# A change to a kernel

A Trainium2 kernel in raw Bass. Each change is traced through the code before it is run; then its result is given, and at the end why.

## The inputs

From the reference program:

~~~python
kernel_name = 'mk_gnn_ffn_d1_gnn_r8_b8a4d5'
~~~

The reference program's inputs, by name, type and shape:

~~~text
x: float32 [1250, 768]
src: int32 [41250]
dst: int32 [41250]
L0_gnn_W1: float32 [768, 768]
L0_gnn_att_src1: float32 [768]
L0_gnn_att_dst1: float32 [768]
L0_gnn_b1: float32 [768]
L0_gnn_W2: float32 [768, 768]
L0_gnn_att_src2: float32 [768]
L0_gnn_att_dst2: float32 [768]
L0_gnn_b2: float32 [768]
L0_ffn_Wqkv: float32 [768, 2304]
L0_ffn_Wproj: float32 [768, 768]
L0_ffn_Wrouter: float32 [768, 8]
L0_ffn_W1: float32 [8, 768, 384]
L0_ffn_W2: float32 [8, 384, 768]
L0_ffn_ln1_g: float32 [768]
L0_ffn_ln1_b: float32 [768]
L0_ffn_ln2_g: float32 [768]
L0_ffn_ln2_b: float32 [768]
~~~

## The kernel

This version passes the check below. Parts that the changes do not touch are left out, as marked.

~~~python
import numpy as np
import concourse.bass as bass
from concourse import mybir
from contextlib import ExitStack
N = 1250
P = 125
T = N // P
D = 768
KD = D // 128
HALF = D // 2
EDGES = 41250
H = 12
HD = D // H
# ... lines 14 to 19 left out
CHUNKS = [(0, 418), (418, 416), (834, 416)]
GQ = 250
NG = N // GQ
UNITS = NG * T // 2
RING = 5
LAG = 3
BANK = 512
# ... lines 27 to 33 left out
class Order:
    def __init__(self, eng, sem):
        self.eng, self.sem, self.base, self.turn, self.n = eng, sem, 0, 0, 0
# ... lines 37 to 39 left out
    def wait(self):
        self.eng.wait_ge(self.sem, self.turn + (self.base + self.n))
# ... lines 42 to 46 left out
def build(nc, x, src, dst, gw1, gas1, gad1, gb1, gw2, gas2, gad2, gb2,
# ... lines 48 to 59 left out
    def put(name, shape, dt, at=None):
        n = int(np.prod(shape[1:])) * size[dt]
        n = (n + 31) // 32 * 32
        if at is None:
# ... lines 64 to 117 left out
    XT = FREE
# ... lines 119 to 121 left out
    val = put("val", [P, H // 2, T, 128], f32, at=VAT)
    HEADS = put.end
    outt = put("outt", [128, H // 2, T * 128], f32, at=VAT)
# ... lines 125 to 128 left out
    raw = put("raw", [128, 2, N], f32, at=put.end)
# ... lines 130 to 132 left out
    prob = put("prob", [P, 3, 2 * GQ], f32, at=put.end)
    prhi = put("prhi", [P, RING, 2 * GQ], f32r, at=put.end)
    prlo = put("prlo", [P, RING, 2 * GQ], f32r, at=put.end)
    vhi = put("vhi", [P, 2, T, 128], f32r, at=put.end)
    vlo = put("vlo", [P, 2, T, HD], f32r, at=put.end)
    rz = put("rz", [HD, 2, GQ], f32, at=put.end)
# ... lines 139 to 144 left out
    wphi = put("wphi", [128, KD, D], f32r, at=XT)
    wplo = put("wplo", [128, KD, D], f32r, at=put.end)
    oxhi = put("oxhi", [128, 2, D - 18], f32r, at=put.end)
    oxlo = put("oxlo", [128, 2, D - 18], f32r, at=put.end)
    wpst = put("wpst", [128, 2, D], f32, at=put.end)
# ... lines 150 to 168 left out
    gel = put("gel", [128, 3, CHUNKS[0][1]], f32, at=put.end)
# ... lines 170 to 174 left out
    top8 = put("top8", [P, T, 8], f32, at=put.end)
    ix8 = put("ix8", [P, T, 8], u32, at=put.end)
    ixf = put("ixf", [P, T, 2], f32, at=put.end)
    iota8 = put("iota8", [P, NE], f32, at=put.end)
    hot = put("hot", [P, 2, T, NE], f32, at=put.end)
    gcol = put("gcol", [P, T, 4], f32, at=put.end)
    ctx = ExitStack()
    with ctx:
        ps = ctx.enter_context(nc.psum_tensor("ps", [128, 8 * BANK], f32))
        sems = {}
        def sem(name):
            if name not in sems:
                sems[name] = ctx.enter_context(nc.semaphore(name))
            return sems[name]
        def bank(b, rows=128, cols=BANK):
            return ps[0:rows, b * BANK:b * BANK + cols]
        def two(b, rows, cols):
            return ps[0:rows, b * BANK:(b + 2) * BANK].rearrange("p (a c) -> p a c", a=2)[:, :, 0:cols]
        def halves(ap):
            return ap.rearrange("p (a c) -> p a c", a=2)
        ENGINES = ("tensor", "vector", "scalar", "gpsimd", "sync")
        def alone(eng):
            eng.sem_inc(sem("passed"), 1)
        def leave(eng, name):
            eng.drain().then_inc(sem(f"left_{name}"), 1)
        def enter(eng, name, phase, others=ENGINES):
            for o in others:
                if o != name:
                    eng.wait_ge(sem(f"left_{o}"), phase)
        def three(pe, o, lhi, llo, rhi, rlo, start, stop):
            pe.matmul(o, lhi, rhi, start=start, stop=False)
            pe.matmul(o, llo, rhi, start=False, stop=False)
            return pe.matmul(o, lhi, rlo, start=False, stop=stop)
        def load_split_sp(sp, n, dram, stage):
            for k in range(KD):
# ... lines 210 to 221 stand in the diff
        def gemm_pe(pe, n, source, ready, hi, lo, whi_, wlo_):
            def transposes(t, u):
                if source is None:
                    return
                ready(t, u)
                pe.wait_ge(sem("tile_lo"), t + (T * n + 1))
                tile = source(t, u)
                for k in range(KD):
                    last = pe.transpose(ps[:, (2 * u + k // 3) * BANK + k % 3 * P:(2 * u + k // 3) * BANK + (k % 3 + 1) * P],
                                        tile[:, k * 128:(k + 1) * 128], ident[0:P, 0:P])
                last.then_inc(sem("tile_raw"), 1)
            def product(t, u):
                pe.wait_ge(sem("tile_lo"), t + (T * n + 3))
                pe.wait_ge(sem("tile_yfree"), t + (T * n + 1))
                for h in range(2):
                    for k in range(KD):
                        last = three(pe, bank(4 + 2 * u + h, P, HALF), hi[:, u, k * P:(k + 1) * P],
                                     lo[:, u, k * P:(k + 1) * P], whi_[:, k, h * HALF:(h + 1) * HALF],
                                     wlo_[:, k, h * HALF:(h + 1) * HALF], k == 0, k == KD - 1)
                last.then_inc(sem("tile_y"), 1)
            transposes(0, 0)
            with pe.Fori(0, T // 2 - 1) as i:
                transposes(2 * i + 1, 1)
                product(2 * i, 0)
                transposes(2 * i + 2, 0)
                product(2 * i + 1, 1)
            transposes(T - 1, 1)
            product(T - 2, 0)
            product(T - 1, 1)
        def gemm_hi(act, n, hi, t, u):
            act.wait_ge(sem("tile_raw"), t + (T * n + 3))
            act.wait_ge(sem("tile_y"), t + (T * n + 1))
            act.activation(halves(hi[:, u, :]), two(2 * u, 128, 3 * P), ACT.Copy).then_inc(sem("tile_hi"), 1)
        def gemm_lo(dve, n, hi, lo, t, u):
            dve.wait_ge(sem("tile_hi"), t + (T * n + 1))
            dve.tensor_tensor(halves(lo[:, u, :]), two(2 * u, 128, 3 * P), halves(hi[:, u, :]).bitcast(f32),
                              ALU.subtract).then_inc(sem("tile_lo"), 1)
# ... lines 259 to 264 left out
        def scores_dve(dve, n, i, u):
# ... lines 266 to 273 left out
            dve.tensor_tensor(halves(hlo[:, ds(t, 1), :].rearrange("p o d -> p (o d)")), y,
                              halves(hhi[:, ds(t, 1), :].rearrange("p o d -> p (o d)")).bitcast(f32), ALU.subtract)\
                .then_inc(sem("tile_yfree"), 1)
        def scores_act(act, n, i, u):
            t = 2 * i + u
            act.wait_ge(sem("tile_y"), t + (T * n + 3))
            act.activation(halves(hhi[:, ds(t, 1), :].rearrange("p o d -> p (o d)")), two(4 + 2 * u, P, HALF), ACT.Copy)\
# ... lines 281 to 313 left out
        def agg_pe(pe, n):
            pe.wait_ge(sem("agg_diag"), n + 1)
            for b, c in ((0, 500), (1, 500), (2, 250)):
                last = pe.matmul(bank(b, P, c), ones[:, :], lg2[:, 0, 500 * b:500 * b + c], start=True, stop=True)
            last.then_inc(sem("agg_esb_raw"), 1)
            def transposes(t, u):
                pe.wait_ge(sem("agg_w"), t + (T * n + 1))
                pe.wait_ge(sem("agg_lo"), t + (T * n + 1))
                for s in range(T):
                    at = (s // 4) * BANK + s % 4 * P
                    last = pe.transpose(ps[0:P, at:at + P], lg2[:, u, s * P:(s + 1) * P], ident[0:P, 0:P])
                last.then_inc(sem("agg_raw"), 1)
            def sums(t, u):
                pe.wait_ge(sem("agg_lo"), t + (T * n + 2))
                pe.wait_ge(sem("agg_read"), t + (T * n + 1))
                for h in range(2):
                    for s in range(T):
                        last = three(pe, bank(3 + 2 * u + h, P, HALF), pthi[:, u, s * P:(s + 1) * P],
# ... lines 332 to 343 left out
        def agg_pool(pool, n, extra=None):
            pool.wait_ge(sem("agg_esb"), 2 * n + 2)
            def candidates(t):
                pool.wait_ge(sem("agg_maxed"), t + (T * n + 1))
                alone(pool)
                pool.tensor_tensor(cand[:, :], esb[:, :], far[:, ds(t, 1), :].rearrange("p o n -> p (o n)"),
                                   ALU.subtract).then_inc(sem("agg_cand"), 1)
# ... lines 351 to 360 left out
        def agg_act(act, n, extra=None):
            act.wait_ge(sem("agg_esb_raw"), n + 1)
            act.activation(halves(esb[:, 0:1000]), two(0, P, 500), ACT.Copy).then_inc(sem("agg_esb"), 1)
            act.activation(esb[:, 1000:N], bank(2, P, 250), ACT.Copy).then_inc(sem("agg_esb"), 1)
# ... lines 365 to 369 left out
            def step(t, u, more, done=None):
# ... lines 371 to 374 left out
                act.activation(halves(pthi[:, u, 0:1000]), two(0, P, 500), ACT.Copy).then_inc(sem("agg_hi"), 1)
                act.activation(pthi[:, u, 1000:N], bank(2, P, 250), ACT.Copy).then_inc(sem("agg_hi"), 1)
                if more:
                    sloped(t + 1, 1 - u)
                if done is not None and extra:
                    extra(done, 1 - u)
# ... lines 381 to 388 left out
        def agg_dve(dve, order, n, finish, finish_steps):
# ... lines 390 to 399 left out
                dve.wait_ge(sem("agg_sl"), t + (T * n + 1))
                dve.wait_ge(sem("agg_m"), t + (T * n + 1))
                dve.scalar_tensor_tensor(lg2[:, u, :], esb[:, :], ed[:, ds(t, 1)], lg2[:, u, :], ALU.add, ALU.max)\
                    .then_inc(sem("agg_l"), 1)
            def weigh(t, u):
                dve.wait_ge(sem("agg_e"), t + (T * n + 1))
                dve.scalar_tensor_tensor(lg2[:, u, :], lg2[:, u, :], 1.0,
                                         cnt[:, ds(t, 1), :].rearrange("p o n -> p (o n)"), ALU.mult, ALU.mult,
                                         accum_out=zsum[:, u, 4:5]).then_inc(sem("agg_w"), 1)
            def lower(t, u):
                dve.wait_ge(sem("agg_hi"), 2 * t + (2 * T * n + 2))
                dve.tensor_tensor(halves(ptlo[:, u, 0:1000]), two(0, P, 500), halves(pthi[:, u, 0:1000]).bitcast(f32), ALU.subtract)
                dve.tensor_tensor(ptlo[:, u, 1000:N], bank(2, P, 250), pthi[:, u, 1000:N].bitcast(f32), ALU.subtract)\
                    .then_inc(sem("agg_lo"), 1)
            def ending(t, u):
                dve.wait_ge(sem("agg_w"), t + (T * n + 1))
                order.did(dve.reciprocal(zsum[:, u, 5:6], zsum[:, u, 4:5]))
                dve.wait_ge(sem("agg_sum"), t + (T * n + 3))
                order.wait()
                finish(t, u)
            def step(t, u, more, done):
                leaky(t, u)
                if more:
                    maximum(t + 1, 1 - u)
                weigh(t, u)
                lower(t, u)
                if done is not None:
                    ending(done, 1 - u)
            maximum(0, 0)
            step(0, 0, True, None)
            with dve.Fori(0, T // 2 - 1) as i:
                order.loop(i, 2 * (2 + 1 + finish_steps))
                step(2 * i + 1, 1, True, 2 * i)
                step(2 * i + 2, 0, True, 2 * i + 1)
            order.end(T // 2 - 1)
# ... lines 435 to 446 stand in the diff
                for m in range(2):
# ... lines 448 to 453 stand in the diff
                        last.then_inc(sem("qk_raw"), 1)
                        if m == c == 0 and between:
                            between()
            def rough(p, e, t):
                if t == 0:
                    pe.wait_ge(sem("q_lo"), 2 * p + e + 1)
                    pe.wait_ge(sem("kst_set"), 2 * p + e + 1)
                    pe.wait_ge(sem("raw_set"), 6 * p + 6)
                    if e == 1:
                        pe.wait_ge(sem("m_set"), 4 * p + 2)
                else:
                    pe.wait_ge(sem("max"), 20 * p + 10 * e + t)
                for c, (a, b) in enumerate(((0, 512), (512, 1024), (1024, N))):
                    last = pe.matmul(bank(c, P, b - a), qst[:, e, t * P:(t + 1) * P],
                                     kst[:, e, a:b], start=True, stop=True)
                last.then_inc(sem("rough"), 1)
            def maxima(p, e):
                pe.wait_ge(sem("max"), 20 * p + 10 * e + T)
                for t in range(T):
                    at = (t // 4) * BANK + t % 4 * P
                    last = pe.transpose(ps[0:1, at:at + P], mcol[:, e, t:t + 1], ident[0:P, 0:P])
# ... lines 475 to 484 stand in the diff
                                     start=False, stop=True)
                last.then_inc(sem("st"), 1)
# ... lines 487 to 493 stand in the diff
                    pe.wait_ge(sem("v_set"), 2 * p + e + 1)
                b = (6 + (NG * e + g) % 2) * BANK
                for z in range(2):
                    kt = 2 * kp + z
                    hi, lo = prhi[:, r, z * GQ:(z + 1) * GQ], prlo[:, r, z * GQ:(z + 1) * GQ]
                    pe.matmul(ps[:, b:b + GQ], vhi[:, e, kt, :], hi, start=kt == 0, stop=False)
# ... lines 500 to 513 stand in the diff
                        maxima(*other)
            def tail(p, e):
                for j in range(UNITS - LAG, UNITS):
                    weighted(p, e, j)
# ... lines 518 to 534 stand in the diff
        def attention_act(act):
            def split_qk(p):
                act.wait_ge(sem("wq_in"), 32 * p + 32)
                if not isinstance(p, int):
# ... lines 539 to 551 stand in the diff
                act.wait_ge(sem("q_hi"), 2 * p + e + 1)
                act.activation(kst[64 - r:128 - r, e, :], raw[r:r + 64, 1, :], ACT.Copy).then_inc(sem("kst_set"), 1)
            def set_q(p, e):
                r = 64 * e
                act.activation(q2[r:r + 64, e, :], qst[r:r + 64, e, :].bitcast(f32), ACT.Copy).then_inc(sem("q2_set"), 1)
            def set_m(p, e):
                r = 64 * (1 - e)
                act.wait_ge(sem("m_raw"), 2 * p + e + 1)
                act.activation(halves(q2[r:r + 1, e, 0:1000]), two(0, 1, 500), ACT.Copy).then_inc(sem("m_set"), 1)
                act.activation(q2[r:r + 1, e, 1000:N], bank(2, 1, 250), ACT.Copy).then_inc(sem("m_set"), 1)
            def exps(p, e, between):
                for j in range(UNITS):
                    n = UNITS * e + j
# ... lines 565 to 588 stand in the diff
            set_k(0, 0)
            set_q(0, 0)
            set_m(0, 0)
# ... lines 592 to 597 stand in the diff
            dve.wait_ge(sem("heads_clear"), 1)
            def split(p, e, step):
                r = 64 * e
                if step == 0:
                    dve.wait_ge(sem("raw_set"), 6 * p + 6)
                    if not isinstance(p, int) or p > 0:
                        dve.wait_ge(sem("st"), PAIR * p + (UNITS * e - UNITS))
                    dve.tensor_copy(qst[r:r + 64, e, :], raw[r:r + 64, 0, :]).then_inc(sem("q_hi"), 1)
                elif step == 1:
                    dve.tensor_copy(kst[r:r + 64, e, :], raw[r:r + 64, 1, :]).then_inc(sem("k_hi"), 1)
                elif step == 2:
                    dve.wait_ge(sem("q_hi"), 2 * p + e + 1)
                    dve.tensor_tensor(qst[64 - r:128 - r, e, :], raw[r:r + 64, 0, :], qst[r:r + 64, e, :].bitcast(f32),
                                      ALU.subtract).then_inc(sem("q_lo"), 1)
                else:
                    dve.wait_ge(sem("k_hi"), 2 * p + e + 1)
                    dve.tensor_tensor(k2[r:r + 64, e, :], raw[r:r + 64, 1, :], kst[r:r + 64, e, :].bitcast(f32),
                                      ALU.subtract).then_inc(sem("qk_split"), 1)
# ... lines 616 to 626 stand in the diff
                if e == g == 0:
                    dve.wait_ge(sem("v_set"), 2 * p + 2)
                b = (6 + slot) * BANK
                order.did(dve.reciprocal(rz[:, slot, :], ps[HD:2 * HD, b:b + GQ]))
                order.wait()
                dve.tensor_tensor(outt[64 * e:64 * e + HD, ds(p, 1), g * GQ:(g + 1) * GQ].rearrange("c o q -> c (o q)"),
                                  ps[0:HD, b:b + GQ], rz[:, slot, :], ALU.mult).then_inc(sem("o_row"), 1)
            def head(p, e, other):
# ... lines 635 to 646 stand in the diff
            def pair(p, last):
                head(p, 0, (p, 1))
                head(p, 1, None if last else (p + 1, 0))
            for step in range(4):
                split(0, 0, step)
            for t in range(T):
                maximum(0, 0, t)
            with dve.Fori(0, H // 2 - 1) as p:
                order.loop(p, 2 * NG)
                pair(p, False)
            order.end(H // 2 - 1)
            pair(H // 2 - 1, True)
        def experts_pe(pe):
            def expert(e):
                pe.wait_ge(sem("w1_lo"), e + 2)
                for c, (at, n) in enumerate(CHUNKS):
                    for f in range(KF):
                        j = KF * c + f
                        pe.wait_ge(sem("gelu"), 9 * e + (j + 1))
                        for k in range(KD):
                            last = three(pe, bank(j % 3, 128, n), w1hi[:, k, f * 128:(f + 1) * 128],
                                         w1lo[:, k, f * 128:(f + 1) * 128], yhi[:, k, at:at + n],
                                         ylo[:, k, at:at + n], k == 0, k == KD - 1)
                        last.then_inc(sem("hid"), 1)
                pe.wait_ge(sem("w2_lo"), e + 2)
                for t in range(T):
                    u = t % 2
                    c = next(c for c, (at, n) in enumerate(CHUNKS) if (t + 1) * P <= at + n)
                    pe.wait_ge(sem("ht"), 9 * e + KF * (c + 1))
                    pe.wait_ge(sem("added"), T * e + (t + 1))
                    for h in range(2):
                        for f in range(KF):
                            last = three(pe, bank(3 + 2 * u + h, P, HALF), hthi[:, f, t * P:(t + 1) * P],
                                         htlo[:, f, t * P:(t + 1) * P], w2hi[:, f, h * HALF:(h + 1) * HALF],
                                         w2lo[:, f, h * HALF:(h + 1) * HALF], f == 0, f == KF - 1)
                    last.then_inc(sem("ey"), 1)
# ... lines 683 to 689 left out
        def _(sp):
# ... lines 691 to 729 left out
            def g2_rows(t, u, more):
                if more:
# ... lines 732 to 757 left out
            with sp.Fori(0, H // 2 - 1) as p:
                load_qk(p + 1)
            sp.wait_ge(sem("qk_raw"), 6 * (H // 2))
            load_split_sp(sp, 3, wproj, wpst)
# ... lines 762 to 796 left out
        def _(pool):
# ... lines 798 to 821 left out
            split_pool(pool, 0, wst, whi, wlo)
# ... lines 823 to 826 left out
            split_pool(pool, 1, wst, whi, wlo)
# ... lines 828 to 830 left out
            def affine(t, u):
                pool.wait_ge(sem("xn_normed"), t + 1)
                pool.tensor_tensor(xnb[:, u, :], xnb[:, u, :], lnrow[:, 0, :], ALU.mult).then_inc(sem("xn_scaled"), 1)
                pool.wait_ge(sem("xn_scaled"), t + 1)
                pool.tensor_tensor(xnb[:, u, :], xnb[:, u, :], lnrow[:, 1, :], ALU.add).then_inc(sem("xn_row"), 1)
            pool.wait_ge(sem("lnrow_in"), 32)
            agg_pool(pool, 1, affine)
            leave(pool, "gpsimd")
            enter(pool, "gpsimd", PH_G2)
            split_pool(pool, 2, wvst, wvhi, wvlo)
            pool.sem_inc(sem("v_copied"), 2)
            def whole(t, u):
                for part, tile, big in (("hi", vxhi, xthi), ("lo", vxlo, xtlo)):
                    if part == "hi":
                        pool.wait_ge(sem("tile_hi"), t + (2 * T + 1))
                    else:
                        pool.wait_ge(sem("tile_lo"), t + (2 * T + 3))
                    alone(pool)
                    last = pool.tensor_copy(big[:, :, ds(t * P, P)], tile[:, u, :].rearrange("p (k c) -> p k c", k=KD))
                last.then_inc(sem("v_copied"), 1)
            with pool.Fori(0, T // 2) as i:
                whole(2 * i, 0)
                whole(2 * i + 1, 1)
            leave(pool, "gpsimd")
            enter(pool, "gpsimd", PH_V)
            order.did(pool.memset(q2[:, :, :].bitcast(f32), 0.0))
            order.did(pool.memset(k2[:, :, :].bitcast(f32), 0.0))
            order.did(pool.memset(vhi[:, :, :, HD:].bitcast(f32), 1.0))
            order.wait()
            order.did(pool.memset(k2[64:65, 0, :].bitcast(f32), 1.0))
            order.did(pool.memset(k2[0:1, 1, :].bitcast(f32), 1.0))
            order.wait()
            pool.sem_inc(sem("heads_clear"), 1)
            pool.sem_inc(sem("wq_lo"), 1)
            def split_qk(p):
# ... lines 866 to 888 stand in the diff
            pool.wait_ge(sem("row2_in"), 32)
            def second(t, u, i):
                xt_ = xn2[:, ds(t, 1), :].rearrange("p o d -> p (o d)")
                at_ = acc[:, ds(t, 1), :].rearrange("p o d -> p (o d)")
                pool.wait_ge(sem("n2_normed"), t + 1)
                alone(pool)
                pool.tensor_tensor(xt_, xt_, row2[:, 0, :], ALU.mult).then_inc(sem("n2_scaled"), 1)
                pool.wait_ge(sem(f"x1r_in{u}"), 16 * i + 16)
                alone(pool)
                pool.tensor_tensor(at_, at_, x1in[:, u, :], ALU.add).then_inc(sem("x1r_free"), 1)
                pool.wait_ge(sem("n2_scaled"), t + 1)
                alone(pool)
                pool.tensor_tensor(xt_, xt_, row2[:, 1, :], ALU.add).then_inc(sem("n2_row"), 1)
            with pool.Fori(0, T // 2) as i:
                second(2 * i, 0, i)
                second(2 * i + 1, 1, i)
            leave(pool, "gpsimd")
            enter(pool, "gpsimd", PH_O)
            pool.sem_inc(sem("w1_lo"), 1)
            pool.sem_inc(sem("w2_lo"), 1)
            def split_w(n, e, st, hi, lo):
                pool.wait_ge(sem(f"{n}_hi"), e + 1)
                pool.tensor_tensor(lo[:, :, :], st[:, :, :], hi[:, :, :].bitcast(f32), ALU.subtract)\
                    .then_inc(sem(f"{n}_lo"), 1)
            split_w("w1", 0, w1st, w1hi, w1lo)
            leave(pool, "gpsimd")
            enter(pool, "gpsimd", PH_T, ("tensor", "vector", "scalar"))
            pool.iota(iota8[:, :], [[1, NE]], base=0, channel_multiplier=0, allow_small_or_imprecise_dtypes=True)\
                .then_inc(sem("iota8"), 1)
            leave(pool, "gpsimd")
            with pool.Fori(0, NE - 1) as e:
                split_w("w2", e, w2st, w2hi, w2lo)
                split_w("w1", e + 1, w1st, w1hi, w1lo)
            split_w("w2", NE - 1, w2st, w2hi, w2lo)
        @block.tensor
        def _(pe):
            pe.wait_ge(sem("consts"), 1)
            pe.wait_ge(sem("edges_f"), 1)
            for a in range(2):
                for c in range(3):
                    last = pe.transpose(ps[:, a * BANK + c * 128:a * BANK + (c + 1) * 128], efl[:, a, c, :], ident[:, :])
            last.then_inc(sem("edges_t"), 1)
            pe.wait_ge(sem("viol"), 1)
            pe.matmul(ps[0:1, 2 * BANK:2 * BANK + 1], viol[:, 0:1], viol[:, 1:2], start=True, stop=True).then_inc(sem("viol_sum"), 1)
# ... lines 933 to 939 left out
            def count_edges(steps):
                turns = steps // 4
                with pe.Fori(0, T // 2) as jj:
                    for v in range(2):
                        pe.wait_ge(sem("block_read"), 2 * jj + v + 1)
                        def turn(r, first, last):
                            for u in range(4):
                                pe.wait_ge(sem("oh_ready"), (2 * jj + v) * steps + r * 4 + (u + 1))
                                for c, (a, b) in enumerate(((0, 512), (512, 1024), (1024, N))):
                                    mm = pe.matmul(ps[0:P, (3 * v + c) * BANK:(3 * v + c) * BANK + b - a],
# ... lines 950 to 956 left out
                        pe.wait_ge(sem("oh_free"), (2 * jj + v + 1) * steps + 4)
# ... lines 958 to 992 left out
            gemm_pe(pe, 3, None, None, oxhi, oxlo, wphi, wplo)
# ... lines 994 to 996 left out
            for t in range(T):
                pe.wait_ge(sem("t2_lo"), t + 1)
                for k in range(KD):
                    at = (t % 2 * 2 + k // 3) * BANK + k % 3 * P
                    last = pe.transpose(ps[:, at:at + P], xn2[:, t, k * 128:(k + 1) * 128], ident[0:P, 0:P])
# ... lines 1002 to 1005 left out
            for c, (at, n) in enumerate(CHUNKS):
                for k in range(KD):
                    last = three(pe, bank(c, NE, n), wrhi[:, k, :], wrlo[:, k, :], yhi[:, k, at:at + n],
# ... lines 1009 to 1011 left out
            for t in range(T):
                last = pe.transpose(ps[0:P, 3 * BANK + t * NE:3 * BANK + (t + 1) * NE], logt[:, t * P:(t + 1) * P], ident[0:NE, 0:NE])
# ... lines 1014 to 1018 left out
        def _(act):
            for t in range(T):
# ... lines 1021 to 1023 left out
                act.activation(esb[:, 0:D], xall[:, t, :], ACT.Copy, accum_out=lnc[:, t, 0:1]).then_inc(sem("ln_sum"), 1)
# ... lines 1025 to 1032 left out
            split_act(act, 0, wst, whi)
# ... lines 1034 to 1036 left out
            with act.Fori(0, T // 2) as jj:
                for v in range(2):
                    act.wait_ge(sem("block_done"), 2 * jj + v + 1)
                    got = ps[0:P, 3 * v * BANK:3 * v * BANK + N]
                    act.activation(cnt[:, ds(2 * jj + v, 1), :].rearrange("p o n -> p (o n)"), got, ACT.Copy)
# ... lines 1042 to 1046 left out
            def normed(t, u):
                act.wait_ge(sem("tile_raw"), t + 1)
                act.activation(tin[:, u, :], xall[:, ds(t, 1), :].rearrange("p o d -> p (o d)"), ACT.Copy,
# ... lines 1050 to 1054 left out
            split_act(act, 1, wst, whi)
# ... lines 1056 to 1076 left out
            split_act(act, 2, wvst, wvhi)
            def v_hi(t, u):
                act.wait_ge(sem("v_copied"), t + 1)
                gemm_hi(act, 2, vxhi, t, u)
            def v_out(t, u):
                act.wait_ge(sem("tile_y"), t + (2 * T + 3))
                act.activation(val[:, :, ds(t, 1), :].rearrange("p (a r) o c -> p a r (o c)", a=2),
                               two(4 + 2 * u, P, HALF).rearrange("p a (r c) -> p a r c", c=128), ACT.Copy)\
                    .then_inc(sem("tile_yfree"), 1)
            v_hi(0, 0)
            with act.Fori(0, T // 2 - 1) as i:
                v_hi(2 * i + 1, 1)
                v_out(2 * i, 0)
                v_hi(2 * i + 2, 0)
                v_out(2 * i + 1, 1)
            v_hi(T - 1, 1)
# ... lines 1093 to 1106 left out
            def o_hi(t, u):
                act.wait_ge(sem("tile_y"), t + (3 * T + 1))
                act.activation(oxhi[:, u, :].rearrange("p (k c) -> p k c", k=KD), outt[:, :, ds(t * P, P)], ACT.Copy)\
# ... lines 1110 to 1121 left out
            with act.Fori(0, T // 2) as i:
                for u in range(2):
                    t = 2 * i + u
                    act.wait_ge(sem("t2_raw"), t + 3)
                    act.activation(yhi[:, :, ds(t * P, P)].rearrange("p (a k) c -> p a k c", a=2),
                                   two(2 * u, 128, 3 * P).rearrange("p a (k c) -> p a k c", c=P), ACT.Copy)\
                        .then_inc(sem("t2_hi"), 1)
            def split_w(n, e, st, hi):
                act.wait_ge(sem(f"{n}_in"), 16 * e + 16)
                act.activation(hi[:, :, :].rearrange("p k c -> p (k c)"), st[:, :, :].rearrange("p k c -> p (k c)"), ACT.Copy)\
# ... lines 1132 to 1136 left out
            act.activation(wrhi[:, :, :], wrst[:, :, :], ACT.Copy).then_inc(sem("wr_hi"), 1)
            for c, (at, n) in enumerate(CHUNKS):
                act.wait_ge(sem("logt_raw"), c + 1)
                act.activation(logt[:, at:at + n], bank(c, NE, n), ACT.Copy).then_inc(sem("logt"), 1)
# ... lines 1141 to 1145 left out
            def expert(e, more):
                act.wait_ge(sem("hid"), 9 * e + 1)
                split_w("w2", e, w2st, w2hi)
                for j in range(KF * len(CHUNKS)):
                    c, f = j // KF, j % KF
                    n = CHUNKS[c][1]
                    act.wait_ge(sem("hid"), 9 * e + (j + 1))
                    act.wait_ge(sem("ht_free"), 9 * e + (j + 1))
                    act.activation(gel[:, j % 3, 0:n], bank(j % 3, 128, n), ACT.Gelu).then_inc(sem("gelu"), 1)
                if more:
# ... lines 1156 to 1160 left out
        def _(dve):
# ... lines 1162 to 1184 left out
            dve.tensor_scalar(flag[0:1, 0:1], ps[0:1, 2 * BANK:2 * BANK + 1], 0.0, None, ALU.is_gt).then_inc(sem("flag"), 1)
            dve.wait_ge(sem("flag"), 1)
            spread = dve.value_load(flag[0:1, 0:1], min_val=0, max_val=1)
            def one_hots(steps, stride):
                turns = steps // 4
                with dve.Fori(0, T) as j:
                    def turn(r, first):
                        for u in range(4):
                            dve.wait_ge(sem("oh_free"), j * steps + r * 4 + (u + 1))
# ... lines 1194 to 1235 left out
            def moments(row, u, c, v):
# ... lines 1237 to 1239 left out
                alone(dve)
# ... lines 1241 to 1287 left out
            def o_lo(t, u):
                dve.wait_ge(sem("tile_hi"), t + (3 * T + 1))
                dve.tensor_tensor(oxlo[:, u, :].rearrange("p (k c) -> p k c", k=KD), outt[:, :, ds(t * P, P)],
                                  oxhi[:, u, :].rearrange("p (k c) -> p k c", k=KD).bitcast(f32), ALU.subtract)\
# ... lines 1292 to 1306 left out
            with dve.Fori(0, T // 2) as i:
                for u in range(2):
                    t = 2 * i + u
                    dve.wait_ge(sem("t2_hi"), t + 1)
                    dve.tensor_tensor(ylo[:, :, ds(t * P, P)].rearrange("p (a k) c -> p a k c", a=2),
                                      two(2 * u, 128, 3 * P).rearrange("p a (k c) -> p a k c", c=P),
                                      yhi[:, :, ds(t * P, P)].rearrange("p (a k) c -> p a k c", a=2).bitcast(f32),
                                      ALU.subtract).then_inc(sem("t2_lo"), 1)
# ... lines 1315 to 1317 left out
            dve.tensor_tensor(wrlo[:, :, :], wrst[:, :, :], wrhi[:, :, :].bitcast(f32), ALU.subtract).then_inc(sem("wr_split"), 1)
            dve.wait_ge(sem("logit_raw"), 1)
            order.did(dve.tensor_copy(logit[:, :, :].rearrange("p t e -> p (t e)"), ps[0:P, 3 * BANK:3 * BANK + T * NE]))
# ... lines 1321 to 1328 left out
            order.did(dve.tensor_tensor(gcol[:, :, 0:1], top8[:, :, 1:2], top8[:, :, 0:1], ALU.subtract))
# ... lines 1330 to 1352 left out
            def expert(e, last):
                for j in range(KF * len(CHUNKS)):
                    c, f = j // KF, j % KF
                    at, n = CHUNKS[c]
# ... lines 1357 to 1359 left out
                    dve.tensor_tensor(htlo[:, f, at:at + n], gel[:, j % 3, 0:n], hthi[:, f, at:at + n].bitcast(f32), ALU.subtract)\
# ... lines 1361 to 1389 left out
~~~

## The check

Each version is built for the chip and then run in the instruction-level simulator with its race detector on. The run must end, and the outputs must be finite and agree with the reference within bounds. A version can fail by a data race, a semaphore race, a deadlock, NaN or inf, wrong values, a read of memory that it has not written, or a refusal by the build. The simulator fills memory that was never written with NaN and refuses most reads of bytes that still belong to an earlier tile.

## Change 1, to the kernel above

~~~diff
--- before.py
+++ after.py
@@ -210,12 +210,12 @@
                 if k >= 2:
                     sp.wait_ge(sem("w_lo"), KD * n + k - 1)
                 sp.dma_start(stage[:, k % 2, :], dram[k * 128:(k + 1) * 128, :]).then_inc(sem(f"w_in{k % 2}"), 16)
-        def split_act(act, n, stage, hi):
-            for k in range(KD):
+        def split_act(act, n, stage, hi, chunks=range(KD)):
+            for k in chunks:
                 act.wait_ge(sem(f"w_in{k % 2}"), 16 * (KD // 2 * n + k // 2 + 1))
                 act.activation(hi[:, k, :], stage[:, k % 2, :], ACT.Copy).then_inc(sem("w_hi"), 1)
-        def split_pool(pool, n, stage, hi, lo):
-            for k in range(KD):
+        def split_pool(pool, n, stage, hi, lo, chunks=range(KD)):
+            for k in chunks:
                 pool.wait_ge(sem("w_hi"), KD * n + k + 1)
                 pool.tensor_tensor(lo[:, k, :], stage[:, k % 2, :], hi[:, k, :].bitcast(f32), ALU.subtract)\
                     .then_inc(sem("w_lo"), 1)
@@ -435,12 +435,23 @@
             step(T - 1, 1, False, T - 2)
             ending(T - 1, 1)
         PV0 = UNITS + RING
-        ROUGH_AT = (5, 7, 9, 11, 12, 14, 16, 18, 20, 21)
-        MAXIMA_AT, SET_K_AT, SET_Q_AT, SPLIT_QK_AT = 23, 2, 9, 13
         PAIR = 2 * UNITS
+        ROUGH_AT = (6, 8, 10, 12, 13, 15, 17, 18, 20, 21)
+        MAXIMA_AT, SET_M_AT, SPLIT_AT, SET_K_AT, SET_Q_AT, SPLIT_QK_AT = 22, 23, 2, 3, 7, 9
+        def place(e, j):
+            n = UNITS * e + j
+            return n % 3, 2 if n < 2 else 3
+        def by_pool(j):
+            return j % 5 in (0, 4)
+        def wait_lo(eng, p, e, j):
+            n = UNITS * e + j
+            pool = by_pool(j)
+            each = sum(by_pool(k) == pool for k in range(PAIR))
+            count = sum(by_pool(k) == pool for k in range(n + 1)) - sum(by_pool(k) == pool for k in range(n + 1, 0))
+            eng.wait_ge(sem("pr_lo_pool" if pool else "pr_lo"), each * p + (count + 3))
         def attention_pe(pe):
             pe.sem_inc(sem("pv"), PV0)
-            def project(p, between=None):
+            def project(p, between=None, ahead=None):
                 pe.wait_ge(sem("wq_lo"), p + 2)
                 if not isinstance(p, int):
                     pe.wait_ge(sem("m_set"), 4 * p)
@@ -448,6 +459,8 @@
                     for c, (at, n) in enumerate(CHUNKS):
                         if m:
                             pe.wait_ge(sem("raw_set"), 6 * p + c + 1)
+                            if c == 2 and ahead:
+                                ahead()
                         for k in range(KD):
                             last = three(pe, bank(c, 128, n), wqhi[:, m, k, :], wqlo[:, m, k, :],
                                          xthi[:, k, at:at + n], xtlo[:, k, at:at + n], k == 0, k == KD - 1)
@@ -475,10 +488,11 @@
                 last.then_inc(sem("m_raw"), 1)
             def scores(p, e, j):
                 g, kp = j // 5, j % 5
-                pe.wait_ge(sem("exp"), PAIR * p + (UNITS * e + j + 1))
+                b, ago = place(e, j)
+                pe.wait_ge(sem("exp"), PAIR * p + (UNITS * e + j - ago + 1 + 3))
                 for z in range(2):
                     kt = 2 * kp + z
-                    o = ps[0:P, (3 + (UNITS * e + j) % 3) * BANK + z * GQ:(3 + (UNITS * e + j) % 3) * BANK + (z + 1) * GQ]
+                    o = ps[0:P, (3 + b) * BANK + z * GQ:(3 + b) * BANK + (z + 1) * GQ]
                     pe.matmul(o, kst[:, e, kt * P:(kt + 1) * P], qst[:, e, g * GQ:(g + 1) * GQ],
                               start=True, stop=False)
                     last = pe.matmul(o, k2[:, e, kt * P:(kt + 1) * P], q2[:, e, g * GQ:(g + 1) * GQ],
@@ -487,7 +501,7 @@
             def weighted(p, e, j):
                 g, kp = j // 5, j % 5
                 r = (UNITS * e + j) % RING
-                pe.wait_ge(sem("pr_lo"), PAIR * p + (UNITS * e + j + 1 + 3))
+                wait_lo(pe, p, e, j)
                 if kp == 0:
                     pe.wait_ge(sem("o_row"), 2 * NG * p + (NG * e + g + 1))
                 if j == 0:
@@ -500,14 +514,17 @@
                     pe.matmul(ps[0:HD, b:b + GQ], vlo[:, e, kt, :], hi, start=False, stop=False)
                     last = pe.matmul(ps[:, b:b + GQ], vhi[:, e, kt, :], lo, start=False, stop=kt == T - 1)
                 last.then_inc(sem("pv"), 1)
+            def start(p, e, between=lambda j: None):
+                pe.wait_ge(sem("m_set"), 4 * p + (2 * e + 2))
+                pe.wait_ge(sem("qk_split"), 2 * p + (e + 1))
+                pe.wait_ge(sem("q2_set"), 2 * p + (e + 1))
+                for j in range(LAG):
+                    scores(p, e, j)
+                    between(j)
             def head(p, e, other):
-                pe.wait_ge(sem("m_set"), 4 * p + 2 * e + 2)
-                pe.wait_ge(sem("qk_split"), 2 * p + e + 1)
-                pe.wait_ge(sem("q2_set"), 2 * p + e + 1)
-                for j in range(UNITS):
+                for j in range(LAG, UNITS):
                     scores(p, e, j)
-                    if j >= LAG:
-                        weighted(p, e, j - LAG)
+                    weighted(p, e, j - LAG)
                     if other is not None and j in ROUGH_AT:
                         rough(*other, ROUGH_AT.index(j))
                     if other is not None and j == MAXIMA_AT:
@@ -518,17 +535,19 @@
             def pair(p, last):
                 head(p, 0, (p, 1))
                 if not last:
-                    project(p + 1, lambda: tail(p, 0))
+                    project(p + 1, lambda: tail(p, 0), lambda: start(p, 1))
                     head(p, 1, (p + 1, 0))
+                    start(p + 1, 0, lambda j: weighted(p, 1, UNITS - LAG + j))
                 else:
-                    tail(p, 0)
+                    start(p, 1, lambda j: weighted(p, 0, UNITS - LAG + j))
                     head(p, 1, None)
-                tail(p, 1)
+                    tail(p, 1)
             pe.wait_ge(sem("heads_clear"), 1)
             project(0)
             for t in range(T):
                 rough(0, 0, t)
             maxima(0, 0)
+            start(0, 0)
             with pe.Fori(0, H // 2 - 1) as p:
                 pair(p, False)
             pair(H // 2 - 1, True)
@@ -539,13 +558,14 @@
                     act.wait_ge(sem("qk_raw"), 6 * p)
                 act.activation(wqhi[:, :, :, :].rearrange("p m k c -> p (m k c)"),
                                wqst[:, :, :, :].rearrange("p m k c -> p (m k c)"), ACT.Copy).then_inc(sem("wq_hi"), 1)
-            def set_raw(p):
-                if not isinstance(p, int):
+            def set_raw(p, chunks=range(6)):
+                if not isinstance(p, int) and chunks[0] == 0:
                     act.wait_ge(sem("qk_split"), 2 * p)
-                for m in range(2):
-                    for c, (at, n) in enumerate(CHUNKS):
-                        act.wait_ge(sem("qk_raw"), 6 * p + 3 * m + c + 1)
-                        act.activation(raw[:, m, at:at + n], bank(c, 128, n), ACT.Copy).then_inc(sem("raw_set"), 1)
+                for j in chunks:
+                    m, c = j // 3, j % 3
+                    at, n = CHUNKS[c]
+                    act.wait_ge(sem("qk_raw"), 6 * p + (j + 1))
+                    act.activation(raw[:, m, at:at + n], bank(c, 128, n), ACT.Copy).then_inc(sem("raw_set"), 1)
             def set_k(p, e):
                 r = 64 * e
                 act.wait_ge(sem("raw_set"), 6 * p + 6)
@@ -565,24 +585,25 @@
                     act.wait_ge(sem("st"), PAIR * p + (n + 1))
                     act.wait_ge(sem("pv"), PAIR * p + (n + 1 + PV0 - RING))
                     act.activation(prhi[:, n % RING, :], bank(3 + n % 3, P, 2 * GQ), ACT.Exp, scale=float(HD) ** -0.5)
-                    act.wait_ge(sem("pr_lo"), PAIR * p + (n + 1))
+                    wait_lo(act, p, e, j - place(e, j)[1])
                     act.activation(prob[:, n % 3, :], bank(3 + n % 3, P, 2 * GQ), ACT.Exp, scale=float(HD) ** -0.5)\
                         .then_inc(sem("exp"), 1)
                     if j in between:
                         between[j]()
             def pair(p, last):
-                steps = {SET_K_AT: lambda: set_k(p, 1), SET_Q_AT: lambda: set_q(p, 1), MAXIMA_AT + 1: lambda: set_m(p, 1)}
+                steps = {SET_K_AT: lambda: set_k(p, 1), SET_Q_AT: lambda: set_q(p, 1), SET_M_AT: lambda: set_m(p, 1)}
+                more = {}
                 if not last:
                     steps[SPLIT_QK_AT] = lambda: split_qk(p + 1)
+                    more = {LAG - 1: lambda: set_raw(p + 1, (5,)), SET_K_AT: lambda: set_k(p + 1, 0),
+                            SET_Q_AT: lambda: set_q(p + 1, 0), SET_M_AT: lambda: set_m(p + 1, 0)}
                 else:
-                    steps[SPLIT_QK_AT] = lambda: split_act(act, 3, wpst, wphi)
+                    for k in range(KD):
+                        (steps, more)[k // 3][5 * (k % 3) + 9] = lambda k=k: split_act(act, 3, wpst, wphi, (k,))
                 exps(p, 0, steps)
                 if not last:
-                    set_raw(p + 1)
-                    exps(p, 1, {SET_K_AT: lambda: set_k(p + 1, 0), SET_Q_AT: lambda: set_q(p + 1, 0),
-                                MAXIMA_AT + 1: lambda: set_m(p + 1, 0)})
-                else:
-                    exps(p, 1, {})
+                    set_raw(p + 1, range(5))
+                exps(p, 1, more)
             act.sem_inc(sem("exp"), 3)
             split_qk(0)
             set_raw(0)
@@ -592,6 +613,13 @@
             with act.Fori(0, H // 2 - 1) as p:
                 pair(p, False)
             pair(H // 2 - 1, True)
+        def lower(eng, p, e, j, done):
+            n = UNITS * e + j
+            eng.wait_ge(sem("exp"), PAIR * p + (n + 1 + 3))
+            if done == "pr_lo_pool":
+                alone(eng)
+            eng.tensor_tensor(prlo[:, n % RING, :], prob[:, n % 3, :], prhi[:, n % RING, :].bitcast(f32), ALU.subtract)\
+                .then_inc(sem(done), 1)
         def attention_dve(dve, order):
             dve.sem_inc(sem("o_row"), 2)
             dve.sem_inc(sem("pr_lo"), 3)
@@ -616,11 +644,6 @@
             def maximum(p, e, t):
                 dve.wait_ge(sem("rough"), 20 * p + (10 * e + t + 1))
                 dve.tensor_reduce(mcol[:, e, t:t + 1], ps[0:P, 0:N], AX.X, ALU.max, negate=True).then_inc(sem("max"), 1)
-            def lower(p, e, j):
-                n = UNITS * e + j
-                dve.wait_ge(sem("exp"), PAIR * p + (n + 1 + 3))
-                dve.tensor_tensor(prlo[:, n % RING, :], prob[:, n % 3, :], prhi[:, n % RING, :].bitcast(f32), ALU.subtract)\
-                    .then_inc(sem("pr_lo"), 1)
             def outputs(p, e, g):
                 slot = (NG * e + g) % 2
                 dve.wait_ge(sem("pv"), PAIR * p + (UNITS * e + 5 * g + 5 + PV0))
@@ -635,12 +658,13 @@
                 for j in range(UNITS):
                     if other is not None and j in ROUGH_AT:
                         maximum(*other, ROUGH_AT.index(j))
-                    lower(p, e, j)
+                    if not by_pool(j):
+                        lower(dve, p, e, j, "pr_lo")
                     done = j - LAG - 2
                     if done >= 0 and done % 5 == 4:
                         outputs(p, e, done // 5)
-                    if other is not None and j < 4:
-                        split(*other, j)
+                    if other is not None and 0 <= j - SPLIT_AT < 4:
+                        split(*other, j - SPLIT_AT)
                 for done in range(UNITS - LAG - 2, UNITS):
                     if done % 5 == 4:
                         outputs(p, e, done // 5)
@@ -866,23 +890,35 @@
                 pool.wait_ge(sem("wq_hi"), p + 1)
                 pool.tensor_tensor(wqlo[:, :, :, :], wqst[:, :, :, :], wqhi[:, :, :, :].bitcast(f32), ALU.subtract)\
                     .then_inc(sem("wq_lo"), 1)
-            def set_v(p, e):
+            def set_v(p, e, part):
                 values = val[:, ds(p, 1), :, HD * e:HD * (e + 1)].rearrange("p o t c -> p (o t) c")
-                pool.wait_ge(sem("pv"), PAIR * p + (UNITS * e - UNITS + PV0))
-                alone(pool)
-                pool.tensor_copy(vhi[:, e, :, 0:HD], values).then_inc(sem("v_hi"), 1)
-                pool.wait_ge(sem("v_hi"), 2 * p + e + 1)
-                alone(pool)
-                pool.tensor_tensor(vlo[:, e, :, :], values, vhi[:, e, :, 0:HD].bitcast(f32), ALU.subtract)\
-                    .then_inc(sem("v_set"), 1)
+                if part == 0:
+                    pool.wait_ge(sem("pv"), PAIR * p + (UNITS * e - UNITS + PV0))
+                    alone(pool)
+                    pool.tensor_copy(vhi[:, e, :, 0:HD], values).then_inc(sem("v_hi"), 1)
+                else:
+                    pool.wait_ge(sem("v_hi"), 2 * p + (e + 1))
+                    alone(pool)
+                    pool.tensor_tensor(vlo[:, e, :, :], values, vhi[:, e, :, 0:HD].bitcast(f32), ALU.subtract)\
+                        .then_inc(sem("v_set"), 1)
+            def head(p, e, steps):
+                for j in range(UNITS):
+                    if by_pool(j):
+                        lower(pool, p, e, j, "pr_lo_pool")
+                    if j in steps:
+                        steps[j]()
+            pool.sem_inc(sem("pr_lo_pool"), 3)
             split_qk(0)
+            set_v(0, 0, 0)
+            set_v(0, 0, 1)
             with pool.Fori(0, H // 2 - 1) as p:
-                for e in range(2):
-                    set_v(p, e)
-                split_qk(p + 1)
-            for e in range(2):
-                set_v(H // 2 - 1, e)
-            split_pool(pool, 3, wpst, wphi, wplo)
+                head(p, 0, {0: lambda: set_v(p, 1, 0), 5: lambda: set_v(p, 1, 1), 10: lambda: split_qk(p + 1)})
+                head(p, 1, {0: lambda: set_v(p + 1, 0, 0), 5: lambda: set_v(p + 1, 0, 1)})
+            steps, more = {0: lambda: set_v(H // 2 - 1, 1, 0), 5: lambda: set_v(H // 2 - 1, 1, 1)}, {}
+            for k in range(KD):
+                (steps, more)[k // 3][5 * (k % 3) + 10] = lambda k=k: split_pool(pool, 3, wpst, wphi, wplo, (k,))
+            head(H // 2 - 1, 0, steps)
+            head(H // 2 - 1, 1, more)
             leave(pool, "gpsimd")
             enter(pool, "gpsimd", PH_ATT)
             pool.sem_inc(sem("x1r_free"), 2)
~~~

### Trace

1. Hunks in order.
- `split_act`, `split_pool` gain `chunks`.
- Constants move. `place`, `by_pool` and `wait_lo` are new, with semaphore `pr_lo_pool`.
- `project` gains `ahead`, called at m=1, c=2.
- `scores` takes its bank (3 to 5) and `exp` count from `place`.
- `weighted` waits through `wait_lo`.
- PE `start` issues the first LAG scores of a head early, and `pair` is reordered.
- ACT: `set_raw` is split into chunks, the `prob` guard becomes `wait_lo`, and the projection split is spread over the last pair.
- `lower` becomes shared. DVE skips j%5 in (0,4) and shifts the splits to j=2..5.
- Pool: `set_v` in two parts, `head` with 20 `lower` per pair, `split_qk` and `split_pool` interleaved.

2. Constants: UNITS = 25, PAIR = 50, PV0 = 30. In a pair 20 units go to Pool and 30 to DVE. UNITS is a multiple of 5, so j%5 equals n%5, and unit n always has the same engine as unit n-5.

3. Does `place` name the right previous user of each score bank? 50%3 = 2. Unit 0 of a pair uses bank 3, last used by unit 48, two back. Unit 1 uses bank 4, last used by 49, two back. Unit 2 uses bank 5, last used by 47, and it waits for 49. `exp` starts at 3. Unit 0 waits for 50p+2, which is unit 48 done. Units 1 and 2 wait for 50p+3, which is unit 49 done. Unit 3 waits for 50p+4, unit 0. At p=0 the values 2, 3, 3 are met by `act.sem_inc(sem("exp"), 3)`. Closed.

4. Does ACT's `wait_lo(act, p, e, j - place(e, j)[1])` guard `prob[:, n % 3, :]`? At n=0 the index is -2, `by_pool(-2)` is false, and `range(-1, 0)` holds only -1, a Pool unit, so the count is 0: `pr_lo` >= 30p+3, all DVE units of the earlier pairs, 48 included. At n=1 the index is -1: `pr_lo_pool` >= 20p+3, unit 49.
At n=2 the index is again -1, on the Pool semaphore, while slot 2 was last read by unit 47 (j=22, DVE). That looks like a gap. ACT, however, already waited at n=0 for all 30p DVE units, 47 among them. At n=3 it is unit 0: `pr_lo_pool` >= 20p+4. At n=25 the index is -3 in head 1, n=22, a DVE unit, and exact. The gap is closed by the n=0 wait.

5. `weighted` waits with n's own engine and an inclusive count: n=0 gives 20p+4, n=49 gives 20p+23, the initial 3 plus 20. The initial increments are `dve.sem_inc(sem("pr_lo"), 3)` and `pool.sem_inc(sem("pr_lo_pool"), 3)`, each semaphore having one incrementing engine, so no wait can be met by mixed increments.

6. Can `prlo`/`prhi` slots be overwritten early? ACT waits `pv` >= 50p+n+26 before writing `prhi`, so unit n-5 is multiplied. `lower` waits for `exp` of n, which follows that. `weighted(n-5)` had waited for its `lower`, so the lower's read of `prhi` is also past. On Pool the operands are all SBUF, as GpSimd requires by the Trainium skill's PSUM page, and fp32 minus a bitcast into f32r is the form `split_pool` uses. Its inputs come from ACT under a semaphore, so the skill's GPSIMD warning on unsynchronised Q7 cores is not touched.

7. Does early `start(p, 1)` inside `project(p+1)` deadlock or collide? Order on PE: m=0 c=0, tail(p,0), c=1, c=2, m=1 c=0, c=1, then `raw_set` >= 6(p+1)+3, start, c=2. ACT finishes `exps(p, 0)`, including `set_m(p,1)` at 23, then `set_raw(p + 1, range(5))`, which needs `qk_raw` up to five, each produced by PE before start, and `qk_split` >= 2(p+1), given by DVE at j=5 of head 0. Scores (p,1,0..2) need exps 22 to 24, done before `set_raw`. ACT then runs exps 25 to 27 and takes chunk 5 at j=2. Bank 2 is not open when start runs, since `ahead()` precedes its first matmul. The banks are 0 to 2 against 3 to 5. Closed.

8. Is `raw` safe? `chunks[0] == 0` skips the `qk_split` wait for (5,), but range(5) ran first on the same engine with the wait. DVE `split(p+1,0,0)` sits at j=2 and waits `raw_set` 6(p+1)+6, which ACT gives after j=2. ACT `set_k` at j=3 waits `q_hi`, which that split gives. No circle: DVE needs only exp of j=2, already issued.

9. `start(p+1, 0, ...)` at the end of the body waits m_set 4p+6, from `set_m(p+1,0)` at j=23; `maxima` is at j=22 after max 10, produced by DVE at j=21. Then scores 0, weighted 22, scores 1, weighted 23, scores 2, weighted 24. Scores 1 needs exp 49, which needs pv of 44 and lower 46, both earlier. Closed.

10. Middle of a head: DVE at j=13 blocks in `maximum` for rough 4, which PE issues after scores 13 (exp 10) and weighted 10 (lower by Pool; o_row for g=2, that is outputs 0, done by DVE at j=9). At j=21 PE needs weighted 18, a DVE lower already issued. Rough 0 at j=6 needs q_lo (DVE j=4) and kst_set (ACT j=3). No circle.

11. `set_v`. `outt` aliases `val` at VAT, so `outputs(p,0,0)` waits v_set 2p+2 at DVE j=9. Pool gives it at j=5 after lower 5. Part 0 at j=0 waits pv 50p+30, met when weighted(p-1,1,24) in start(p,0) ends; its Pool lower came earlier. In head 1, `set_v(p+1,0)` waits 50p+55, the tail of head 0, and touches column p+1 of `val`, which outputs of p do not write. `vlo` in part 1 follows the same wait in Pool program order, and `v_hi` counts 2p+e+1 match the new sequence (0,0),(0,1),(1,0).

12. `split_qk(p+1)` on Pool after lower 10 waits wq_hi from ACT at j=9, which waited qk_raw 6(p+1), so project(p) is past `wqlo`. project(p+1) waits wq_lo p+3, matching. `load_qk`'s body is left out, so its own waits are unseen.

13. Last pair: ACT takes chunks at 9, 14, 19 in each head, Pool at 10, 15, 20; neither collides with 3, 7, 23 or 0, 5. Chunk 2's DMA waits w_lo 19, given by Pool at j=10. `lambda k=k` binds properly. `sp.wait_ge(sem("qk_raw"), 36)` precedes the load, so the early `wplo` writes follow the last projection. The full layout at XT is left out; the old order of Pool put no wait on the last pair's end either, beyond pv of pair 4.

14. Names: `lower` in `agg_dve` is its own local; the shared one is defined in `build`. `start` as a local function does not touch the `start=` keywords. One added semaphore is small beside the 256 on the core, of which some are reserved.

15. No fault stands. The riskiest access is ACT's `prob` slot 2 write at n=2 of a pair, whose own wait names the other engine's semaphore; it is closed by the n=0 wait for `pr_lo` >= 30p+3. The residue is in unseen SP code and layout. The forecast is a pass.

Verdict before the run: it passes the check (chance of passing: 88 in 100).

### Result

The version passed the check.

## Why change 1 passed

A near version failed with a data race:

~~~text
PsumBankConflict: PSUM bank conflict (core 0): PE WRITE(ps) and the earlier Activation READ(ps) both use PSUM bank 4, partitions 0-31, and nothing orders them: the earlier instruction is Activation instruction #389 and engine PE is only synchronized with Activation instructions through #387.
Prior Instruction I-6670 : ACT Activation wait:S[pr_lo]>=R[Activation_tmp_6667] out=[dt.float32@prob_104_set+500:[[1500, 125], [1, 500]]] in=[dt.float32@ps_set+2048:[[4096, 125], [1, 500]], 0, 0.125, 0] func=ActivationFunctionType.Exp  update:S[exp]++1
[cut]
~~~

From that version to this one:

~~~diff
--- before.py
+++ after.py
@@ -439,4 +439,7 @@
         ROUGH_AT = (6, 8, 10, 12, 13, 15, 17, 18, 20, 21)
         MAXIMA_AT, SET_M_AT, SPLIT_AT, SET_K_AT, SET_Q_AT, SPLIT_QK_AT = 22, 23, 2, 3, 7, 9
+        def place(e, j):
+            n = UNITS * e + j
+            return n % 3, 2 if n < 2 else 3
         def by_pool(j):
             return j % 5 in (0, 4)
@@ -486,8 +489,9 @@
             def scores(p, e, j):
                 g, kp = j // 5, j % 5
-                pe.wait_ge(sem("exp"), PAIR * p + (UNITS * e + j + 1))
+                b, ago = place(e, j)
+                pe.wait_ge(sem("exp"), PAIR * p + (UNITS * e + j - ago + 1 + 3))
                 for z in range(2):
                     kt = 2 * kp + z
-                    o = ps[0:P, (3 + (UNITS * e + j) % 3) * BANK + z * GQ:(3 + (UNITS * e + j) % 3) * BANK + (z + 1) * GQ]
+                    o = ps[0:P, (3 + b) * BANK + z * GQ:(3 + b) * BANK + (z + 1) * GQ]
                     pe.matmul(o, kst[:, e, kt * P:(kt + 1) * P], qst[:, e, g * GQ:(g + 1) * GQ],
                               start=True, stop=False)
@@ -582,5 +586,5 @@
                     act.wait_ge(sem("pv"), PAIR * p + (n + 1 + PV0 - RING))
                     act.activation(prhi[:, n % RING, :], bank(3 + n % 3, P, 2 * GQ), ACT.Exp, scale=float(HD) ** -0.5)
-                    wait_lo(act, p, e, j - 3)
+                    wait_lo(act, p, e, j - place(e, j)[1])
                     act.activation(prob[:, n % 3, :], bank(3 + n % 3, P, 2 * GQ), ACT.Exp, scale=float(HD) ** -0.5)\
                         .then_inc(sem("exp"), 1)
~~~

The weakest place is the seam between pairs. Units rotate over three score banks, `3 + n % 3`, but PAIR is 50 and 50 % 3 = 2. Units 0 and 1 of a pair therefore reuse the banks of the previous pair's units 48 and 49, two units back. `place` returns 2 for `n < 2`, and `scores` waits for `exp` at 50p+2 and 50p+3, which are units 48 and 49.

The near version waited for 50p+n+1, always three units back. For unit 1 that is unit 48, while bank 4 was still being read for unit 49. The message fits: `ps_set+2048` is bank 4, `prob_104_set+500` is slot 1 = 49 % 3, and the `pr_lo` wait is for unit 46, a DVE unit. So the pair is very likely unit 49's second Exp against unit 1's scores. Unit 0 had cover elsewhere: `start` waits `m_set`, which `set_m` raises after unit 48.

The kernel before the change used the same count safely, because `tail(p, 1)` waited for `pr_lo` through unit 49 before the next pair's scores.

`wait_lo(act, p, e, j - place(e, j)[1])` makes the same correction for `prob`; a race there alone is not run. The deciding rule, order any two engines on one PSUM bank and quadrant, comes from the Trainium skill and the message.

On a chip. No chip run of this version is shown, and a pass in the simulator leaves that open.

The trace in hindsight. The forecast was right. Step 3 decided it: it recounted 50 % 3 = 2 and showed units 0 and 1 waiting for units 48 and 49, exactly the ordering whose absence failed the near version. Step 4 did the same for `prob`, including unit 2, whose own wait names Pool while slot 2 was read by DVE unit 47. Steps 12 and 13 leaned on left-out lines, the body of `load_qk` and the layout at XT; the pass settles both doubts for the simulator.

To carry over. When work is moved across a loop seam, recount every rotating bank and slot whose number does not divide the units per trip, and check whether a wait that used to come before the seam now comes after it.
